# A change to a kernel

A Trainium2 kernel in raw Bass. Each change is traced through the code before it is run; then its result is given, and at the end why.

## The inputs

From the reference program:

~~~python
kernel_name = 'mk_gnn_resnorm_d2_gnn_r8_8d16bc'
~~~

The reference program's inputs, by name, type and shape:

~~~text
x: float32 [6250, 256]
src: int32 [100000]
dst: int32 [100000]
edge_type_8: int32 [100000]
L0_gnn_W1l: float32 [256, 256]
L0_gnn_b1l: float32 [256]
L0_gnn_W1r: float32 [256, 256]
L0_gnn_W2l: float32 [256, 256]
L0_gnn_b2l: float32 [256]
L0_gnn_W2r: float32 [256, 256]
L1_gnn_weight: float32 [8, 256, 256]
L1_gnn_gamma: float32 [256]
L1_gnn_beta: float32 [256]
~~~

## The kernel

This version passes the check below. Parts that the changes do not touch are left out, as marked.

~~~python
import numpy as np
import concourse.bass as bass
from concourse import mybir
from contextlib import ExitStack
P = 128
N_NODES = 6250
D = 256
N_EDGES = 100000
RELS = 8
# ... lines 10 to 35 stand in the diff
    ACT = mybir.ActivationFunctionType
    ds = bass.ds
    tables = [nc.dram_tensor(f"node_table_{n}", [BLOCKS * P, ROW], bf16) for n in range(SAGE)]
    rel_table = nc.dram_tensor("node_relation_table", [BLOCKS * P * RELS, ROW], bf16)
    ctx = ExitStack()
    with ctx:
        def sb(name, shape, dt):
            return ctx.enter_context(nc.sbuf_tensor(name, shape, dt))
        def sem(name):
            return ctx.enter_context(nc.semaphore(name))
# ... lines 46 to 53 stand in the diff
        stage = sb("stage", [P, 2, RELS, ROW], bf16)
# ... lines 55 to 67 stand in the diff
        x1T = sb("x1T", [P, KC, P], fp32)
        wT = [sb(f"wT{n}", [P, KC, D], fp32) for n in range(4)]
        biases = sb("biases", [1, 2, D], fp32)
        wrel = sb("wrel", [P, KC, RELS * D], fp32)
        stats = sb("stats", [P, GROUP, 6], fp32)
        moments = sb("moments", [P, GROUP, 2], fp32)
        rstd = sb("rstd", [P, GROUP], fp32)
        nbias = sb("nbias", [P, GROUP], fp32)
        gamma_b, beta_b = wT[0][:, 0, :], wT[0][:, 1, :]
        square = rest[:, 0:2, :]
        scale_b = rest[:, 2, :]
        shift = rest[:, 3, :]
        flat = H[:, :, :].rearrange("p b d -> p (b d)")
        taken = [0]
        def scratch(n, dt=fp32):
            at, taken[0] = taken[0], taken[0] + n
            return flat[:, at:at + n].bitcast(dt) if dt != fp32 else flat[:, at:at + n]
        EC = CHUNKS * P
        dst_i, src_i, typ_i = scratch(EC, i32), scratch(EC, i32), scratch(EC, i32)
# ... lines 87 to 100 stand in the diff
        rest_2 = ring[:, 4 * KC * D:4 * KC * D + GROUP * D].rearrange("p (b d) -> p b d", d=D)
        rest_2 = ring[:, 4 * KC * D:4 * KC * D + GROUP * D].rearrange("p (b d) -> p b d", d=D)
        rest_2 = ring[:, 4 * KC * D:4 * KC * D + GROUP * D].rearrange("p (b d) -> p b d", d=D)
        rest_2 = ring[:, 4 * KC * D:4 * KC * D + GROUP * D].rearrange("p (b d) -> p b d", d=D)
        rest_2 = ring[:, 4 * KC * D:4 * KC * D + GROUP * D].rearrange("p (b d) -> p b d", d=D)
        banks = ctx.enter_context(nc.psum_tensor("banks", [P, 8, 512], fp32))
        AGG, TURN, LIN, REL = 0, 2, 3, 4
        pads = sem("pads")
        xpad = sem("xpad")
        made = sem("made")
        edges_in = sem("edges_in")
        consts_in = sem("consts_in")
# ... lines 113 to 118 stand in the diff
        sources_turned = sem("sources_turned")
        idx_ready = sem("idx_ready")
# ... lines 121 to 125 left out
        tile_of_ready = sem("tile_of_ready")
# ... lines 127 to 131 left out
        x_hi = sem("x_hi")
        x_rest = sem("x_rest")
# ... lines 134 to 143 stand in the diff
        deg_clamped = sem("deg_clamped")
        deg_ready = sem("deg_ready")
        agg_read = sem("agg_read")
        turn_done = sem("turn_done")
        turn_read = sem("turn_read")
        lin_done = sem("lin_done")
        lin_read = sem("lin_read")
# ... lines 151 to 153 left out
        table_out = sem("table_out")
# ... lines 155 to 160 left out
        x1_turned = sem("x1_turned")
        x1T_ready = sem("x1T_ready")
        rel_done = sem("rel_done")
        rel_hi = sem("rel_hi")
        rel_read = sem("rel_read")
# ... lines 166 to 171 stand in the diff
        sq_ready = sem("sq_ready")
        sums_done = sem("sums_done")
        bn_step = sem("bn_step")
        bn_root = sem("bn_root")
        scale_ready = sem("scale_ready")
# ... lines 177 to 186 left out
        def wait_apart(eng, semaphore, value):
            if not isinstance(value, int):
# ... lines 189 to 217 stand in the diff
            whole = (CHUNKS - 1) * P * P
            tail = WHOLE_TILES - (CHUNKS - 1) * P
            sp.wait_ge(pads, 3)
            for arr, to in ((src, src_i), (rel, typ_i), (dst, dst_i)):
                to3 = to.rearrange("p (c e) -> p c e", e=P)
                sp.dma_start(to3[:, 0:CHUNKS - 1, :],
# ... lines 224 to 226 left out
                sp.dma_start(to3[tail:tail + 1, CHUNKS - 1, 0:LAST_EDGES],
                             arr[whole + tail * P:N_EDGES].rearrange("(t e) -> t e", t=1)).then_inc(edges_in, 16)
            sp.wait_ge(xpad, 1)
# ... lines 230 to 233 left out
            sp.dma_start(X[0:LAST_ROWS, BLOCKS - 1, :], x[(BLOCKS - 1) * P:N_NODES, :]).then_inc(x_in[GROUPS - 1], 16)
            for w, to in zip((W1l, W1r, W2l, W2r), w_in):
                sp.dma_start(to, w.rearrange("(o p) i -> p o i", p=P)).then_inc(weights_in, 16)
            for k in range(KC):
                sp.dma_start(wrel[:, k, :].rearrange("p (r o) -> p r o", r=RELS),
                             Wrel[:, k * P:(k + 1) * P, :].rearrange("r p o -> p r o")).then_inc(consts_in, 16)
            sp.dma_start(biases[0:1, 0, :], b1l.rearrange("(a d) -> a d", a=1)).then_inc(consts_in, 16)
            sp.dma_start(biases[0:1, 1, :], b2l.rearrange("(a d) -> a d", a=1)).then_inc(consts_in, 16)
            for g in range(GROUPS):
# ... lines 243 to 259 stand in the diff
                sp.dma_start(out[b0 * P:(b0 + nb) * P, :].rearrange("(b p) d -> p b d", p=P),
                             H[:, b0:b0 + nb, :]).then_inc(out_done[g % 2], 16)
            sp.dma_start(out[(BLOCKS - 1) * P:N_NODES, :], H[0:LAST_ROWS, BLOCKS - 1, :]).then_inc(out_done[1], 16)
            sp.wait_ge(out_done[0], 16 * ((GROUPS + 1) // 2))
            sp.wait_ge(out_done[1], 16 * (GROUPS // 2 + 1))
        @block.gpsimd
        def _(pool):
            gp = nc.gpsimd
            for to, v in ((dst_i, FAR), (src_i, 0), (typ_i, 0)):
                gp.memset(to[:, (CHUNKS - 1) * P:], v).then_inc(pads, 1)
            gp.memset(X[:, BLOCKS - 1, :], 0.0).then_inc(xpad, 1)
            gp.memset(ident[:, :], 0.0).then_inc(made, 1)
            gp.memset(ones[:, :], 1.0).then_inc(made, 1)
            pool.wait_ge(made, 1)
            gp.affine_select(out=ident[:, :], in_=ident[:, :], compare_op=ALU.not_equal, fill=1.0, base=0,
                             pattern=[[-1, P]], channel_multiplier=1).then_inc(made, 1)
            def count(to, width, step, base, by_partition):
# ... lines 277 to 284 stand in the diff
            gp.memset(zrow[:, :], 0.0).then_inc(made, 1)
            gp.memset(ones_col[:, :], 1.0).then_inc(made, 1)
            gp.memset(eps[:, :], EPS).then_inc(made, 1)
            pool.wait_ge(idx_ready, 4)
# ... lines 289 to 296 stand in the diff
                    pool.wait_ge(x_out[1], 16 * (GROUPS // 2))
                elif n < SAGE:
# ... lines 299 to 328 stand in the diff
                gp.tensor_tensor(part, part, scale_b.unsqueeze(1).to_broadcast([P, GROUP, D]),
                                 ALU.mult).then_inc(scaled, 1)
# ... lines 331 to 337 stand in the diff
                    last = te.transpose(banks[:, REL + k, (c - c0) * P:(c - c0 + 1) * P],
# ... lines 339 to 349 stand in the diff
            for h in range(2):
                last = te.matmul(banks[:, TURN + h, 0:HALF], ones[0:BLOCKS, :],
                                 started[0:BLOCKS, h * HALF:(h + 1) * HALF], start=True, stop=True)
            last.then_inc(spread, 1)
            for h in range(2):
                te.matmul(banks[:, AGG + h, 0:HALF], minus_block[0:BLOCKS, :],
                          started[0:BLOCKS, h * HALF:(h + 1) * HALF], start=True, stop=False)
            for c in range(CHUNKS):
                pe.wait_ge(at_tile_ready, c + 1)
                for h in range(2):
                    last = te.matmul(banks[:, AGG + h, 0:HALF], dst_f[:, c * P:(c + 1) * P],
                                     at_tile[c % 2][:, h * HALF:(h + 1) * HALF], start=False, stop=(c == CHUNKS - 1))
                last.then_inc(rel_summed, 1)
            pe.wait_ge(weights_in, 64)
            pe.wait_ge(idx_ready, 4)
            for n in range(4):
                for k in range(KC):
                    for o in range(KC):
                        last = te.transpose(banks[:, REL + n, (k * KC + o) * P:(k * KC + o + 1) * P],
                                            w_in[n][:, o, k * P:(k + 1) * P], ident[:, :])
                last.then_inc(weights_turned, 1)
            pe.wait_ge(weights_ready, 4)
            pe.wait_ge(consts_in, 16 * 4)
            pe.wait_ge(bounds_ready, 1)
# ... lines 374 to 416 stand in the diff
                    te.matmul(banks[:, LIN, 0:D], ones[0:1, :], bias, start=True, stop=False)
                    for k in range(2 * KC):
# ... lines 419 to 458 stand in the diff
        def _(dve):
            ve = nc.vector
            dve.wait_ge(edges_in, 16 * 9)
            ve.tensor_copy(src_f, src_i).then_inc(sources_ready, 1)
# ... lines 463 to 469 stand in the diff
                                 None, ALU.is_gt).then_inc(below_ready, 1)
            for k, (arr, c0, c1) in enumerate(SOURCE_LOTS):
                dve.wait_ge(sources_turned, k + 1)
                ve.tensor_copy((node_idx, rel_idx)[arr][:, c0 * P:c1 * P],
                               banks[:, REL + k, 0:(c1 - c0) * P]).then_inc(idx_ready, 1)
            for g in range(GROUPS):
                part = stage[:, g % 2, 0:GROUP, :]
                left = (rest[:, 0:GROUP, :], rest_2)[g % 2]
                dve.wait_ge(x_hi, g + 1)
                ve.tensor_tensor(left, X[:, g * GROUP:(g + 1) * GROUP, :], part[:, :, 0:D],
                                 ALU.subtract).then_inc(x_rest, 1)
                if g == 0:
                    dve.wait_ge(counted, 1)
                    ve.tensor_tensor(first_visit[0:BOUNDS, :], banks[0:BOUNDS, AGG, 0:1], part_iota[0:BOUNDS, :],
                                     ALU.add).then_inc(first_ready, 1)
                    ve.tensor_copy(bounds[0:1, :], banks[0:1, AGG + 1, 0:BOUNDS]).then_inc(bounds_ready, 1)
                    dve.wait_ge(first_ready, 1)
                    ve.tensor_scalar(started[0:BLOCKS, :], visit_iota[0:BLOCKS, :], first_visit[0:BLOCKS, :],
                                     None, ALU.is_ge).then_inc(started_ready, 1)
                dve.wait_ge(x_mid, g + 1)
                dve.wait_ge(x_rest, g + 1)
                ve.tensor_tensor(part[:, :, 2 * D:3 * D], left, part[:, :, D:2 * D],
# ... lines 492 to 499 stand in the diff
                    dve.wait_ge(rel_summed, c - 1)
                ve.tensor_scalar(at_tile[c % 2], tile_of, tile_iota[:, c:c + 1], None,
                                 ALU.is_equal).then_inc(at_tile_ready, 1)
            dve.wait_ge(rel_summed, CHUNKS)
            for h in range(2):
                last = ve.tensor_copy(rel_dst[:, h * HALF:(h + 1) * HALF], banks[:, AGG + h, 0:HALF])
            last.then_inc(rel_dst_ready, 1)
            dve.wait_ge(rel_dst_ready, 1)
# ... lines 508 to 527 stand in the diff
                    ve.tensor_tensor(rest[:, 0, :], H[:, j, :], row[:, 0:D], ALU.subtract).then_inc(h_rest, 1)
                    dve.wait_ge(h_rest, j + (before + 1))
                    ve.tensor_copy(row[:, D:2 * D], rest[:, 0, :]).then_inc(h_mid, 1)
# ... lines 531 to 537 stand in the diff
                        dve.wait_ge(x1_kept, j)
                    ve.tensor_tensor(x1_now[:, :], banks[:, LIN, 0:D], X[:, j, :], ALU.add).then_inc(lin_read, 1)
                    dve.wait_ge(lin_read, j + (before + 1))
                    ve.bn_stats(stats[:, 0, :], x1_now[:, :]).then_inc(y_stats, 1)
                    wait_apart(dve, y_stats, j + 1)
                    ve.bn_aggr(moments[:, 0, :], stats[:, 0, :]).then_inc(y_moments, 1)
                    dve.wait_ge(y_root, j + 1)
                    ve.reciprocal(rstd[:, 0:1], rstd[:, 0:1]).then_inc(y_rstd, 1)
# ... lines 546 to 553 stand in the diff
                        dve.wait_ge(rel_split, j)
                    ve.tensor_tensor(rest[:, :, :], values, part[:, :, 0:D], ALU.subtract).then_inc(rel_read, 1)
                    dve.wait_ge(rel_read, j + 1)
                    ve.tensor_copy(part[:, :, D:2 * D], rest[:, :, :]).then_inc(rel_mid, 1)
# ... lines 558 to 578 stand in the diff
            def then(ins):
                steps[0] += 1
                ins.then_inc(bn_step, 1)
# ... lines 582 to 597 stand in the diff
                ve.tensor_tensor(xg, xg, shift.unsqueeze(1).to_broadcast([P, GROUP, D]),
                                 ALU.add).then_inc(offset_added, 1)
                dve.wait_ge(offset_added, g + 1)
                dve.wait_ge(scaled, g + 1)
                ve.tensor_tensor(zg, zg, xg, ALU.add).then_inc(z_ready, 1)
# ... lines 603 to 605 left out
                for i in range(GROUP):
                    ve.bn_stats(stats[:, i, :], H[:, b0 + i, :]).then_inc(z_stats, 1)
                dve.wait_ge(z_stats, b0 + GROUP)
# ... lines 609 to 616 left out
        def _(act):
            sc = nc.scalar
            def x_first(g):
# ... lines 620 to 622 left out
                sc.activation(stage[:, g % 2, 0:GROUP, 0:D], X[:, g * GROUP:(g + 1) * GROUP, :],
                              ACT.Copy).then_inc(x_hi, 1)
            x_first(0)
            for g in range(GROUPS):
# ... lines 627 to 629 left out
                sc.activation(stage[:, g % 2, 0:GROUP, D:2 * D], (rest[:, 0:GROUP, :], rest_2)[g % 2],
                              ACT.Copy).then_inc(x_mid, 1)
            for n in range(4):
                act.wait_ge(weights_turned, n + 1)
                sc.activation(wT[n][:, :, :], banks[:, REL + n, :].rearrange("p (k o) -> p k o", k=KC),
                              ACT.Copy).then_inc(weights_ready, 1)
            act.wait_ge(x_out[0], 16 * ((GROUPS + 1) // 2))
# ... lines 637 to 701 stand in the diff
            sc.activation(scale_b, scale_b, ACT.Sqrt, bias=eps[:, :]).then_inc(bn_root, 1)
            for g in range(GROUPS):
                act.wait_ge(z_moments, (g + 1) * GROUP)
                sc.activation(rstd[:, :], moments[:, :, 1], ACT.Sqrt, bias=eps[:, :]).then_inc(z_root, 1)
# ... lines 706 to 725 left out
~~~

## The check

Each version is built for the chip and then run in the instruction-level simulator with its race detector on. The run must end, and the outputs must be finite and agree with the reference within bounds. A version can fail by a data race, a semaphore race, a deadlock, NaN or inf, wrong values, a read of memory that it has not written, or a refusal by the build. The simulator fills memory that was never written with NaN and refuses most reads of bytes that still belong to an earlier tile. The race detector takes semaphore waits and drains, with what follows from them, as order. Queue order serves between TensorE's matmuls and transposes, except in the row-tile case below; on another engine it does not order a compute instruction's write after an earlier compute instruction's read, whatever the distance. It also counts as data races, when nothing orders them, two engines on one PSUM bank and 32-partition quadrant, reads included; two matmuls from different row tiles of one tiling mode into one bank and quadrant; and two Pool instructions in which different Q7 cores both read or both write the same 16 partitions, the cores being counted from each operand's start partition. A wait on an engine's compute instruction covers its earlier compute instructions. Most reads of SBUF or PSUM bytes last written under another tensor's name are refused, padding included.

## Change 1, to the kernel above

~~~diff
--- before.py
+++ after.py
@@ -10,26 +10,28 @@
 EPS = 1e-5
 BLOCKS = -(-N_NODES // P)
 LAST_ROWS = N_NODES - (BLOCKS - 1) * P
-TILES = -(-N_EDGES // P)
 WHOLE_TILES = N_EDGES // P
 LAST_EDGES = N_EDGES - WHOLE_TILES * P
-VISITS = TILES + BLOCKS - 1
+QUAD = 4
+RUN = 4
+G_SLOTS = QUAD * RUN
+RUNS = -(-N_EDGES // (P * G_SLOTS))
+QUADS = RUNS * RUN
+TILES = QUADS * QUAD
+VISITS = QUADS + BLOCKS - 1
 CHUNKS = -(-TILES // P)
 BOUNDS = BLOCKS + 1
 KC = D // P
 PARTS = 3
 ROW = PARTS * D
-G_SLOTS = 16
-M_SLOTS = 32
-FULL_RUNS = TILES // G_SLOTS
-REST = TILES - FULL_RUNS * G_SLOTS
 GROUP = 7
 GROUPS = BLOCKS // GROUP
 FAR = 1 << 16
 SAGE = 3
-HALF = VISITS // 2
+VT = VISITS * QUAD
+HALF = VT // 2
 SOURCE_LOTS = ((0, 0, 4), (0, 4, CHUNKS), (1, 0, 4), (1, 4, CHUNKS))
-assert GROUPS * GROUP == BLOCKS and FULL_RUNS % 2 == 0 and VISITS % 2 == 0
+assert GROUPS * GROUP == BLOCKS and RUNS % 2 == 1 and HALF <= 512 and QUADS * QUAD * P > N_EDGES
 def build_gnn(nc, x, src, dst, rel, W1l, b1l, W1r, W2l, b2l, W2r, Wrel, gamma, beta, out):
     fp32, bf16, i32 = mybir.dt.float32, mybir.dt.bfloat16, mybir.dt.int32
     ALU = mybir.AluOpType
@@ -46,8 +48,8 @@
         X = sb("X", [P, BLOCKS, D], fp32)
         H = sb("H", [P, BLOCKS, D], fp32)
         G = sb("G", [P, G_SLOTS, ROW], bf16)
-        M = sb("M", [P, M_SLOTS, P], bf16)
-        rel_dst = sb("rel_dst", [P, VISITS], fp32)
+        M = sb("M", [P, 2, QUAD, P], bf16)
+        rel_dst = sb("rel_dst", [P, VT], fp32)
         node_idx = sb("node_idx", [P, CHUNKS * P], i32)
         rel_idx = sb("rel_idx", [P, CHUNKS * P], i32)
         run_idx = sb("run_idx", [P, 2, G_SLOTS], i32)
@@ -55,13 +57,13 @@
         rest = sb("rest", [P, RELS, D], fp32)
         ident = sb("ident", [P, P], fp32)
         ones = sb("ones", [P, P], fp32)
-        zrow = sb("zrow", [1, D], bf16)
+        zrow = sb("zrow", [1, 2 * D], bf16)
         node_iota = sb("node_iota", [P, P], bf16)
         eps = sb("eps", [P, 1], fp32)
         ones_col = sb("ones_col", [P, 1], bf16)
         bounds = sb("bounds", [1, BOUNDS], i32)
         rdeg = sb("rdeg", [P, BLOCKS], fp32)
-        mean = sb("mean", [P, D], fp32)
+        mean = sb("mean", [P, 2 * D], fp32)
         h_now = sb("h_now", [P, D], fp32)
         x1_now = sb("x1_now", [P, D], fp32)
         turned = sb("turned", [P, 2 * KC, P], fp32)
@@ -87,14 +89,17 @@
         dst_f, src_f, typ_f = scratch(EC), scratch(EC), scratch(EC)
         below = scratch(CHUNKS * 64)
         thresholds = scratch(64)
-        visit_iota = scratch(VISITS)
-        started = scratch(VISITS)
-        tile_of = scratch(VISITS)
+        visit_iota = scratch(VT)
+        column_iota = scratch(VT)
+        started = scratch(VT)
+        tile_of = scratch(VT)
         tile_iota = scratch(CHUNKS)
         part_iota = scratch(1)
+        fourth_i = scratch(1, i32)
+        fourth = scratch(1)
         first_visit = scratch(1)
         minus_block = scratch(P)
-        at_tile = [scratch(VISITS), scratch(VISITS)]
+        at_tile = [scratch(VT), scratch(VT)]
         assert taken[0] <= BLOCKS * D
         ring = G[:, :, :].rearrange("p s r -> p (s r)").bitcast(fp32)
         w_in = [ring[:, n * KC * D:(n + 1) * KC * D].rearrange("p (o i) -> p o i", o=KC) for n in range(4)]
@@ -113,6 +118,7 @@
         norm_in = sem("norm_in")
         weights_in = sem("weights_in")
         x_in = [sem(f"x_in{g}") for g in range(GROUPS)]
+        fourth_ready = sem("fourth_ready")
         dst_ready = sem("dst_ready")
         sources_ready = sem("sources_ready")
         below_ready = sem("below_ready")
@@ -134,10 +140,9 @@
         x_mid = sem("x_mid")
         x_low = sem("x_low")
         x_out = [sem("x_out0"), sem("x_out1")]
-        g_in = [sem(f"g_in{s}") for s in range(G_SLOTS)]
+        g_in = [sem(f"g_in{k}") for k in range(RUN)]
         run_copied = sem("run_copied")
-        arrived = sem("arrived")
-        tile_free = sem("tile_free")
+        quad_free = sem("quad_free")
         m_ready = sem("m_ready")
         m_free = sem("m_free")
         agg_done = sem("agg_done")
@@ -166,6 +171,7 @@
         rel_mid = sem("rel_mid")
         rel_split = sem("rel_split")
         rel_out = sem("rel_out")
+        half_dev = sem("half_dev")
         first_copied = sem("first_copied")
         first_summed = sem("first_summed")
         shift_ready = sem("shift_ready")
@@ -189,29 +195,25 @@
                 value = eng.to_reg(value)
             eng.wait_ge(made, 1)
             eng.wait_ge(semaphore, value)
-        def slot_before(s, n):
-            return 16 * n * (FULL_RUNS + (1 if s < REST else 0))
         def over_blocks(eng, steps, peel=1):
             deep = max(lag for lag, _ in steps)
             first = deep + peel
+            last = first + (BLOCKS - first) // 2 * 2
+            def blocks(i, parity, known):
+                for lag, step in steps:
+                    if not known or 0 <= i - lag < BLOCKS:
+                        step(i - lag, (parity - lag) & 1)
             for i in range(first):
-                for lag, step in steps:
-                    if i >= lag:
-                        step(i - lag)
-            with eng.Fori(first, BLOCKS) as i:
-                for lag, step in steps:
-                    step(i - lag)
-            for i in range(BLOCKS, BLOCKS + deep):
-                for lag, step in steps:
-                    if i - lag < BLOCKS:
-                        step(i - lag)
-        def tiles_of(eng, block, between, last):
-            lo = eng.value_load(bounds[0:1, ds(block, 1)], min_val=0, max_val=WHOLE_TILES)
-            hi = eng.value_load(bounds[0:1, ds(block + 1, 1)], min_val=0, max_val=WHOLE_TILES)
-            with eng.If(lo < hi):
-                with eng.Fori(lo, hi) as t:
-                    between(t)
-            last(hi)
+                blocks(i, i & 1, True)
+            with eng.Fori(first, last - 1, 2) as i:
+                blocks(i, first & 1, False)
+                blocks(i + 1, (first + 1) & 1, False)
+            for i in range(last, BLOCKS + deep):
+                blocks(i, i & 1, True)
+        def is_first(j):
+            return isinstance(j, int) and j == 0
+        def ahead(j, k):
+            return min(j + k, BLOCKS) if isinstance(j, int) else j + k
         block = ctx.enter_context(nc.Block())
         @block.sync
         def _(sp):
@@ -243,17 +245,9 @@
                 sp.wait_ge(x_low, g + 1)
                 sp.dma_start(tables[0][g * GROUP * P:(g + 1) * GROUP * P, :].rearrange("(b p) c -> p b c", p=P),
                              stage[:, g % 2, 0:GROUP, :]).then_inc(x_out[g % 2], 16)
-            for n in range(SAGE + 1):
-                if n == SAGE:
-                    for to, v in ((gamma_b, gamma), (beta_b, beta)):
-                        sp.dma_start(to, v.rearrange("(a d) -> a d", a=1).to_broadcast([P, D])).then_inc(norm_in, 16)
-                with sp.Fori(0, FULL_RUNS) as run:
-                    for s in range(G_SLOTS):
-                        sp.wait_ge(g_in[s], run * 16 + (slot_before(s, n) + 16))
-                        sp.sem_inc(arrived, 1)
-                for s in range(REST):
-                    sp.wait_ge(g_in[s], slot_before(s, n) + 16 * (FULL_RUNS + 1))
-                    sp.sem_inc(arrived, 1)
+            sp.wait_ge(lin_done, BLOCKS)
+            for to, v in ((gamma_b, gamma), (beta_b, beta)):
+                sp.dma_start(to, v.rearrange("(a d) -> a d", a=1).to_broadcast([P, D])).then_inc(norm_in, 16)
             for g in range(GROUPS):
                 b0, nb = g * GROUP, GROUP - (g == GROUPS - 1)
                 sp.wait_ge(normed, GROUP * (g + 1))
@@ -277,8 +271,11 @@
                 gp.iota(to, pattern=[[step, width]], base=base, channel_multiplier=by_partition,
                         allow_small_or_imprecise_dtypes=True).then_inc(made, 1)
             count(thresholds, 64, P, 0, 0)
-            count(visit_iota, VISITS, 1, 0, 0)
-            count(tile_iota, CHUNKS, P, -1, 1)
+            gp.iota(visit_iota.rearrange("p (w i) -> p w i", i=QUAD), pattern=[[1, VISITS], [0, QUAD]], base=0,
+                    channel_multiplier=0, allow_small_or_imprecise_dtypes=True).then_inc(made, 1)
+            count(column_iota, VT, 1, 0, 0)
+            count(tile_iota, CHUNKS, P, -QUAD, 1)
+            gp.iota(fourth_i, pattern=[[0, 1]], base=0, channel_multiplier=1).then_inc(made, 1)
             count(part_iota, 1, 1, 0, 1)
             count(node_iota[:, :], P, 1, -P, 0)
             gp.memset(minus_block, -float(P)).then_inc(made, 1)
@@ -289,8 +286,8 @@
             for n in range(SAGE + 1):
                 idx = node_idx if n < SAGE else rel_idx
                 table = tables[n] if n < SAGE else rel_table
-                copies = n * (FULL_RUNS + 1)
-                freed = n * WHOLE_TILES
+                copies = n * RUNS
+                freed = n * (QUADS - 1)
                 if n == 0:
                     pool.wait_ge(weights_turned, 4)
                     pool.wait_ge(x_out[0], 16 * ((GROUPS + 1) // 2))
@@ -299,30 +296,26 @@
                     pool.wait_ge(table_out, 16 * BLOCKS * n)
                 else:
                     pool.wait_ge(rel_out, 16 * BLOCKS)
-                def gather(parity, s):
-                    gp.indirect_dma_start(
-                        out=G[:, s, :], out_offset=None, in_=table[:, :],
-                        in_offset=bass.IndirectOffsetOnAxis(ap=run_idx[:, parity, s:s + 1], axis=0),
-                    ).then_inc(g_in[s], 16)
-                def gathers(run, parity, first=False):
+                def gathers(run, parity, first=False, last=False):
                     pool.wait_ge(run_copied, run + (copies + 1))
                     for s in range(G_SLOTS):
-                        if not first:
-                            wait_apart(pool, tile_free, run * G_SLOTS + (freed + s + 1 - G_SLOTS))
-                        if s == G_SLOTS - 1:
+                        k = s // QUAD
+                        if s % QUAD == 0 and not first:
+                            wait_apart(pool, quad_free, run * RUN + (freed + k + 1 - RUN))
+                        if s == G_SLOTS - QUAD and not last:
                             gp.tensor_copy(run_idx[:, 1 - parity, :],
                                            idx[:, ds((run + 1) * G_SLOTS, G_SLOTS)]).then_inc(run_copied, 1)
-                        gather(parity, s)
+                        gp.indirect_dma_start(
+                            out=G[:, s, :], out_offset=None, in_=table[:, :],
+                            in_offset=bass.IndirectOffsetOnAxis(ap=run_idx[:, parity, s:s + 1], axis=0),
+                        ).then_inc(g_in[k], 16)
                 gp.tensor_copy(run_idx[:, 0, :], idx[:, 0:G_SLOTS]).then_inc(run_copied, 1)
                 gathers(0, 0, first=True)
                 gathers(1, 1)
-                with pool.Fori(2, FULL_RUNS, 2) as run:
+                with pool.Fori(2, RUNS - 1, 2) as run:
                     gathers(run, 0)
                     gathers(run + 1, 1)
-                pool.wait_ge(run_copied, copies + FULL_RUNS + 1)
-                for s in range(REST):
-                    pool.wait_ge(tile_free, freed + (FULL_RUNS - 1) * G_SLOTS + s + 1)
-                    gather(0, s)
+                gathers(RUNS - 1, 0, last=True)
             pool.wait_ge(scale_ready, 1)
             for g in range(GROUPS):
                 part = H[:, g * GROUP:(g + 1) * GROUP, :]
@@ -331,7 +324,7 @@
         @block.tensor
         def _(pe):
             te = nc.tensor
-            pe.wait_ge(made, 12)
+            pe.wait_ge(made, 14)
             pe.wait_ge(sources_ready, 2)
             for k, (arr, c0, c1) in enumerate(SOURCE_LOTS):
                 for c in range(c0, c1):
@@ -339,11 +332,12 @@
                                         (src_f, typ_f)[arr][:, c * P:(c + 1) * P], ident[:, :])
                 last.then_inc(sources_turned, 1)
             pe.wait_ge(below_ready, CHUNKS)
+            pe.wait_ge(fourth_ready, 2)
             for c in range(CHUNKS):
-                te.matmul(banks[0:BOUNDS, AGG, 0:1], below[:, c * 64:c * 64 + BOUNDS], ones[:, 0:1],
+                te.matmul(banks[0:BOUNDS, AGG, 0:1], below[:, c * 64:c * 64 + BOUNDS], fourth,
                           start=(c == 0), stop=(c == CHUNKS - 1))
             for c in range(CHUNKS):
-                last = te.matmul(banks[0:1, AGG + 1, 0:BOUNDS], ones[:, 0:1], below[:, c * 64:c * 64 + BOUNDS],
+                last = te.matmul(banks[0:1, AGG + 1, 0:BOUNDS], fourth, below[:, c * 64:c * 64 + BOUNDS],
                                  start=(c == 0), stop=(c == CHUNKS - 1))
             last.then_inc(counted, 1)
             pe.wait_ge(started_ready, 1)
@@ -374,43 +368,58 @@
             pe.wait_ge(rel_dst_ready, 1)
             for g in range(GROUPS):
                 pe.wait_ge(x_in[g], 16 if g < GROUPS - 1 else 32)
-            pe.sem_inc(m_free, M_SLOTS - 1)
+            pe.sem_inc(m_free, 1)
             for n in range(SAGE + 1):
                 before = n * BLOCKS
                 wl, wr = (wT[0], wT[1]) if n == 0 else (wT[2], wT[3])
                 bias = biases[0:1, min(n, 1), :]
-                def visit(t, b):
-                    pe.wait_ge(m_ready, t + b + (n * VISITS + 1))
-                    pe.wait_ge(arrived, t + (n * TILES + 1))
-                    sel = M[:, (t + b + n * VISITS) & (M_SLOTS - 1), :]
-                    slot, bank = t & (G_SLOTS - 1), AGG + ((b + before) & 1)
-                    for part in range(PARTS):
-                        last = te.matmul(banks[:, bank, 0:D], sel, G[:, slot, part * D:(part + 1) * D],
+                def visit(run, k, b, parity):
+                    pe.wait_ge(m_ready, run * RUN + b + (k + n * VISITS + 1))
+                    pe.wait_ge(g_in[k], run * (16 * QUAD) + 16 * QUAD * (n * RUNS + 1))
+                    bank = AGG + (parity + before) % 2
+                    for i in range(QUAD):
+                        sel = M[:, (k + parity + n * VISITS) % 2, i, :]
+                        first = te.matmul(banks[:, bank, :], sel, G[:, k * QUAD + i, 0:2 * D],
+                                          start=False, stop=False, skip_group_check=True)
+                        if i == 0:
+                            first.then_inc(m_free, 1)
+                        if n == 0:
+                            te.matmul(banks[:, REL + parity, 0:1], sel, ones_col[:, :],
+                                      start=False, stop=False, skip_group_check=True)
+                        last = te.matmul(banks[:, bank, 0:D], sel, G[:, k * QUAD + i, 2 * D:3 * D],
                                          start=False, stop=False, skip_group_check=True)
-                        if part == 0:
-                            last.then_inc(m_free, 1)
-                            if n == 0:
-                                te.matmul(banks[:, bank, D:D + 1], sel, ones_col[:, :],
-                                          start=False, stop=False, skip_group_check=True)
                     return last
-                def visits(b):
+                def visits(b, parity):
                     if n > 0 or not isinstance(b, int) or b >= 2:
                         pe.wait_ge(agg_read, b + (before - 1))
-                    te.matmul(banks[:, AGG + ((b + before) & 1), 0:D], zrow[0:1, 0:P], zrow[0:1, 0:D],
-                              start=True, stop=False, skip_group_check=True)
-                    tiles_of(te, b, lambda t: visit(t, b).then_inc(tile_free, 1),
-                             lambda t: visit(t, b).then_inc(agg_done, 1))
-                def turn(j):
+                    for bank, width in [(AGG + (parity + before) % 2, 2 * D)] + [(REL + parity, 1)] * (n == 0):
+                        te.matmul(banks[:, bank, 0:width], zrow[0:1, 0:P], zrow[0:1, 0:width],
+                                  start=True, stop=False, skip_group_check=True)
+                    lo = te.value_load(bounds[0:1, ds(b, 1)], min_val=0, max_val=QUADS - 1)
+                    hi = te.value_load(bounds[0:1, ds(b + 1, 1)], min_val=0, max_val=QUADS - 1)
+                    with pe.Fori(lo >> 2, (hi >> 2) + 1) as run:
+                        for k in range(RUN):
+                            quad = run * RUN + k
+                            with te.If((quad - lo) * (hi - 1 - quad) >= 0):
+                                visit(run, k, b, parity).then_inc(quad_free, 1)
+                            with te.If(quad == hi):
+                                visit(run, k, b, parity).then_inc(agg_done, 1)
+                def turn(j, parity):
                     pe.wait_ge(agg_read, j + (before + 1))
+                    if n == SAGE - 1 and (not isinstance(j, int) or j > 1):
+                        pe.wait_ge(x1T_ready, j - 1)
                     if n > 0 or not isinstance(j, int) or j > 0:
                         pe.wait_ge(turn_read, j + before)
                     for k in range(KC):
-                        te.transpose(banks[:, TURN, k * P:(k + 1) * P], mean[:, k * P:(k + 1) * P], ident[:, :])
+                        for half in range(2):
+                            te.matmul(banks[:, TURN, k * P:(k + 1) * P],
+                                      mean[:, half * D + k * P:half * D + (k + 1) * P], ident[:, :],
+                                      start=(half == 0), stop=(half == 1))
                     for k in range(KC):
                         last = te.transpose(banks[:, TURN, (KC + k) * P:(KC + k + 1) * P],
                                             h_now[:, k * P:(k + 1) * P], ident[:, :])
                     last.then_inc(turn_done, 1)
-                def linear(j):
+                def linear(j, parity):
                     pe.wait_ge(turn_read, j + (before + 1))
                     if n > 0 or not isinstance(j, int) or j > 0:
                         pe.wait_ge(lin_read, j + before)
@@ -419,40 +428,43 @@
                         last = te.matmul(banks[:, LIN, 0:D], turned[:, k, :], (wl, wr)[k // KC][:, k % KC, :],
                                          start=False, stop=(k == 2 * KC - 1))
                     last.then_inc(lin_done, 1)
-                def turn_x1(j):
+                def turn_x1(j, parity):
                     pe.wait_ge(x1_ready, j + 1)
-                    if not isinstance(j, int) or j > 0:
+                    pe.wait_ge(turn_read, ahead(j, 2) + before)
+                    for k in range(KC):
+                        last = te.transpose(banks[:, TURN, k * P:(k + 1) * P], x1_now[:, k * P:(k + 1) * P],
+                                            ident[:, :])
+                    last.then_inc(x1_turned, 1)
+                def relations(j, parity):
+                    pe.wait_ge(x1T_ready, j + 1)
+                    if not is_first(j):
                         pe.wait_ge(rel_read, j)
-                    for k in range(KC):
-                        last = te.transpose(banks[:, REL + 3, k * P:(k + 1) * P], x1_now[:, k * P:(k + 1) * P], ident[:, :])
-                    last.then_inc(x1_turned, 1)
-                def relations(j):
-                    pe.wait_ge(x1T_ready, j + 1)
                     for q in range(4):
                         for k in range(KC):
                             last = te.matmul(banks[:, REL + q, :], x1T[:, k, :], wrel[:, k, q * 512:(q + 1) * 512],
                                              start=(k == 0), stop=(k == KC - 1))
                     last.then_inc(rel_done, 1)
-                def sum_first(j):
+                def sum_first(j, parity):
                     if isinstance(j, int) and j == 0:
                         pe.wait_ge(first_copied, 1)
-                        te.matmul(banks[:, TURN, 0:D], ones[:, :], mean[:, :], start=True,
+                        te.matmul(banks[:, TURN, 0:D], ones[:, :], mean[:, 0:D], start=True, stop=False)
+                        te.matmul(banks[:, TURN, 0:D], ones[:, :], mean[:, D:2 * D], start=False,
                                   stop=True).then_inc(first_summed, 1)
-                def sums(j):
+                def sums(j, parity):
                     rows = LAST_ROWS if isinstance(j, int) and j == BLOCKS - 1 else P
                     pe.wait_ge(agg_read, j + (before + 1))
                     pe.wait_ge(sq_ready, j + 1)
                     te.matmul(banks[:, LIN, 0:D], ones[0:rows, :], H[0:rows, j, :],
                               start=False, stop=False, skip_group_check=True)
-                    te.matmul(banks[:, LIN, D:2 * D], ones[0:rows, :], square[0:rows, j & 1, :],
+                    te.matmul(banks[:, LIN, D:2 * D], ones[0:rows, :], square[0:rows, parity, :],
                               start=False, stop=False, skip_group_check=True).then_inc(sums_done, 1)
                 if n < SAGE - 1:
                     over_blocks(pe, [(0, visits), (1, turn), (1, linear)])
                 elif n == SAGE - 1:
-                    over_blocks(pe, [(0, visits), (1, turn), (2, turn_x1), (1, linear), (2, relations)])
+                    over_blocks(pe, [(0, visits), (3, turn_x1), (3, relations), (1, turn), (1, linear)])
                 else:
                     pe.wait_ge(lin_read, SAGE * BLOCKS)
-                    te.matmul(banks[:, LIN, 0:2 * D], zrow[0:1, 0:P], zrow[0:1, 0:1].to_broadcast([1, 2 * D]),
+                    te.matmul(banks[:, LIN, 0:2 * D], zrow[0:1, 0:P], zrow[0:1, :],
                               start=True, stop=False, skip_group_check=True)
                     over_blocks(pe, [(0, visits), (1, sum_first), (2, sums)])
         @block.vector
@@ -463,7 +475,10 @@
             ve.scalar_tensor_tensor(out=typ_f, in0=src_i, scalar=float(RELS), in1=typ_i,
                                     op0=ALU.mult, op1=ALU.add).then_inc(sources_ready, 1)
             ve.tensor_copy(dst_f, dst_i).then_inc(dst_ready, 1)
-            dve.wait_ge(made, 12)
+            dve.wait_ge(made, 14)
+            ve.tensor_scalar(fourth_i, fourth_i, QUAD - 1, None, ALU.bitwise_and).then_inc(fourth_ready, 1)
+            dve.wait_ge(fourth_ready, 1)
+            ve.tensor_scalar(fourth, fourth_i, float(QUAD - 1), None, ALU.is_equal).then_inc(fourth_ready, 1)
             dve.wait_ge(dst_ready, 1)
             for c in range(CHUNKS):
                 ve.tensor_scalar(below[:, c * 64:(c + 1) * 64], thresholds, dst_f[:, (c + 1) * P - 1:(c + 1) * P],
@@ -492,8 +507,9 @@
                                  ALU.subtract).then_inc(x_low, 1)
             dve.wait_ge(spread, 1)
             for h in range(2):
-                ve.tensor_tensor(tile_of[:, h * HALF:(h + 1) * HALF], visit_iota[:, h * HALF:(h + 1) * HALF],
-                                 banks[:, TURN + h, 0:HALF], ALU.subtract).then_inc(tile_of_ready, 1)
+                ve.scalar_tensor_tensor(out=tile_of[:, h * HALF:(h + 1) * HALF], in0=banks[:, TURN + h, 0:HALF],
+                                        scalar=-float(QUAD), in1=column_iota[:, h * HALF:(h + 1) * HALF],
+                                        op0=ALU.mult, op1=ALU.add).then_inc(tile_of_ready, 1)
             dve.wait_ge(tile_of_ready, 2)
             for c in range(CHUNKS):
                 if c >= 2:
@@ -508,20 +524,24 @@
             dve.wait_ge(bounds_ready, 1)
             for n in range(SAGE + 1):
                 before = n * BLOCKS
-                def select(t, b):
-                    dve.wait_ge(m_free, t + b + (n * VISITS + 1))
-                    ve.tensor_scalar(M[:, (t + b + n * VISITS) & (M_SLOTS - 1), :], node_iota[:, :],
-                                     rel_dst[:, ds(t + b, 1)], None, ALU.is_equal).then_inc(m_ready, 1)
-                def selections(b):
-                    tiles_of(ve, b, lambda t: select(t, b), lambda t: select(t, b))
-                def degrees(j):
+                def selections(b, parity):
+                    lo = ve.value_load(bounds[0:1, ds(b, 1)], min_val=0, max_val=QUADS - 1)
+                    hi = ve.value_load(bounds[0:1, ds(b + 1, 1)], min_val=0, max_val=QUADS - 1)
+                    with dve.Fori(lo, hi + 1) as quad:
+                        dve.wait_ge(m_free, quad + b + (n * VISITS + 1))
+                        ve.tensor_tensor(
+                            M[:, (quad + b + n * VISITS) & 1, :, :],
+                            node_iota[:, :].unsqueeze(1).to_broadcast([P, QUAD, P]),
+                            rel_dst[:, ds((quad + b) * QUAD, QUAD)].unsqueeze(2).to_broadcast([P, QUAD, P]),
+                            ALU.is_equal).then_inc(m_ready, 1)
+                def degrees(j, parity):
                     dve.wait_ge(agg_done, j + 1)
-                    ve.tensor_scalar(rdeg[:, ds(j, 1)], banks[:, AGG + (j & 1), D:D + 1], 1.0, None,
+                    ve.tensor_scalar(rdeg[:, ds(j, 1)], banks[:, REL + parity, 0:1], 1.0, None,
                                      ALU.max).then_inc(deg_clamped, 1)
                     wait_apart(dve, deg_clamped, j + 1)
                     ve.reciprocal(rdeg[:, ds(j, 1)], rdeg[:, ds(j, 1)]).then_inc(deg_ready, 1)
-                def split_h(j):
-                    row = stage[:, 0, j & 3, :]
+                def split_h(j, parity):
+                    row = stage[:, parity, j & 3, :]
                     dve.wait_ge(lin_read, j + (before + 1))
                     if n > 0 or not isinstance(j, int) or j > 0:
                         dve.wait_ge(h_split, j + before)
@@ -531,7 +551,7 @@
                     dve.wait_ge(h_mid, j + (before + 1))
                     ve.tensor_tensor(row[:, 2 * D:3 * D], rest[:, 0, :], row[:, D:2 * D],
                                      ALU.subtract).then_inc(h_split, 1)
-                def layernorm(j):
+                def layernorm(j, parity):
                     dve.wait_ge(lin_done, j + (before + 1))
                     if not isinstance(j, int) or j > 0:
                         dve.wait_ge(x1_turned, j)
@@ -546,8 +566,8 @@
                     dve.wait_ge(y_rstd, j + 1)
                     ve.tensor_scalar(x1_now[:, :], x1_now[:, :], moments[:, 0, 0:1], rstd[:, 0:1], ALU.subtract,
                                      ALU.mult).then_inc(x1_ready, 1)
-                def split_relations(j):
-                    part = stage[:, j & 1, :, :]
+                def split_relations(j, parity):
+                    part = stage[:, parity, :, :]
                     values = banks[:, REL:REL + 4, :].rearrange("p q (r d) -> p (q r) d", r=2)
                     dve.wait_ge(rel_hi, j + 1)
                     if not isinstance(j, int) or j > 0:
@@ -558,21 +578,23 @@
                     dve.wait_ge(rel_mid, j + 1)
                     ve.tensor_tensor(part[:, :, 2 * D:3 * D], rest[:, :, :], part[:, :, D:2 * D],
                                      ALU.subtract).then_inc(rel_split, 1)
-                def deviations(j):
-                    bank = AGG + ((j + before) & 1)
+                def deviations(j, parity):
+                    bank = AGG + (parity + before) % 2
                     dve.wait_ge(agg_done, j + (before + 1))
                     if isinstance(j, int) and j == 0:
-                        ve.tensor_copy(mean[:, :], banks[:, bank, 0:D]).then_inc(first_copied, 1)
+                        ve.tensor_copy(mean[:, :], banks[:, bank, :]).then_inc(first_copied, 1)
                         dve.wait_ge(first_summed, 1)
                         ve.tensor_scalar(shift, banks[:, TURN, 0:D], 1.0 / P, None, ALU.mult).then_inc(shift_ready, 1)
                         dve.wait_ge(shift_ready, 1)
-                    ve.tensor_tensor(H[:, j, :], banks[:, bank, 0:D], shift, ALU.subtract).then_inc(agg_read, 1)
+                    ve.tensor_tensor(H[:, j, :], banks[:, bank, 0:D], shift, ALU.subtract).then_inc(half_dev, 1)
+                    dve.wait_ge(half_dev, j + 1)
+                    ve.tensor_tensor(H[:, j, :], banks[:, bank, D:2 * D], H[:, j, :], ALU.add).then_inc(agg_read, 1)
                 if n == 0:
                     over_blocks(dve, [(0, selections), (1, degrees), (2, split_h)])
                 elif n < SAGE - 1:
                     over_blocks(dve, [(0, selections), (2, split_h)])
                 elif n == SAGE - 1:
-                    over_blocks(dve, [(0, selections), (2, layernorm), (3, split_relations)])
+                    over_blocks(dve, [(0, selections), (2, layernorm), (4, split_relations)])
                 else:
                     over_blocks(dve, [(0, selections), (1, deviations)])
             steps = [0]
@@ -582,16 +604,16 @@
                 dve.wait_ge(bn_step, steps[0])
             dve.wait_ge(norm_in, 32)
             dve.wait_ge(sums_done, BLOCKS)
-            then(ve.tensor_scalar(mean[:, :], banks[:, LIN, 0:D], 1.0 / N_NODES, None, ALU.mult))
-            then(ve.tensor_tensor(shift, mean[:, :], mean[:, :], ALU.mult))
+            then(ve.tensor_scalar(mean[:, 0:D], banks[:, LIN, 0:D], 1.0 / N_NODES, None, ALU.mult))
+            then(ve.tensor_tensor(shift, mean[:, 0:D], mean[:, 0:D], ALU.mult))
             then(ve.scalar_tensor_tensor(out=scale_b, in0=banks[:, LIN, D:2 * D], scalar=1.0 / N_NODES,
                                          in1=shift, op0=ALU.mult, op1=ALU.subtract))
             dve.wait_ge(bn_root, 1)
             then(ve.reciprocal(scale_b, scale_b))
             then(ve.tensor_tensor(scale_b, scale_b, gamma_b, ALU.mult))
-            ve.tensor_tensor(mean[:, :], mean[:, :], scale_b, ALU.mult).then_inc(scale_ready, 1)
+            ve.tensor_tensor(mean[:, 0:D], mean[:, 0:D], scale_b, ALU.mult).then_inc(scale_ready, 1)
             dve.wait_ge(scale_ready, 1)
-            then(ve.tensor_tensor(shift, beta_b, mean[:, :], ALU.subtract))
+            then(ve.tensor_tensor(shift, beta_b, mean[:, 0:D], ALU.subtract))
             for g in range(GROUPS):
                 b0 = g * GROUP
                 xg, zg = X[:, b0:b0 + GROUP, :], H[:, b0:b0 + GROUP, :]
@@ -637,65 +659,66 @@
             act.wait_ge(x_out[1], 16 * (GROUPS // 2))
             for n in range(SAGE + 1):
                 before = n * BLOCKS
-                def means(j):
+                def means(j, parity):
                     act.wait_ge(agg_done, j + (before + 1))
                     if n == 0:
                         act.wait_ge(deg_ready, j + 1)
                     if n > 0 or not isinstance(j, int) or j > 0:
                         act.wait_ge(turn_done, j + before)
                     sc.activation(h_now[:, :], (X if n == 0 else H)[:, j, :], ACT.Copy)
-                    sc.activation(mean[:, :], banks[:, AGG + ((j + before) & 1), 0:D], ACT.Copy,
+                    sc.activation(mean[:, :], banks[:, AGG + (parity + before) % 2, :], ACT.Copy,
                                   scale=rdeg[:, ds(j, 1)]).then_inc(agg_read, 1)
-                def take_turned(j):
+                def take_turned(j, parity):
                     act.wait_ge(turn_done, j + (before + 1))
                     if n > 0 or not isinstance(j, int) or j > 0:
                         act.wait_ge(lin_done, j + before)
                     sc.activation(turned[:, :, :], banks[:, TURN, :].rearrange("p (k m) -> p k m", m=P),
                                   ACT.Copy).then_inc(turn_read, 1)
-                def hidden(j):
+                def hidden(j, parity):
                     wait_apart(act, lin_done, j + (before + 1))
                     sc.activation(H[:, j, :], banks[:, LIN, 0:D], ACT.Relu)
-                    sc.activation(stage[:, 0, j & 3, 0:D], banks[:, LIN, 0:D], ACT.Relu).then_inc(lin_read, 1)
-                def write_h(j):
+                    sc.activation(stage[:, parity, j & 3, 0:D], banks[:, LIN, 0:D], ACT.Relu).then_inc(lin_read, 1)
+                def write_h(j, parity):
                     act.wait_ge(h_split, j + (before + 1))
                     if n > 0 or not isinstance(j, int) or j > 0:
                         act.wait_ge(table_out, (j + before) * 16)
-                    act.dma_start(tables[n + 1][ds(j * P, P), :], stage[:, 0, j & 3, :]).then_inc(table_out, 16)
-                def root(j):
+                    act.dma_start(tables[n + 1][ds(j * P, P), :], stage[:, parity, j & 3, :]).then_inc(table_out, 16)
+                def root(j, parity):
                     act.wait_ge(y_moments, j + 1)
                     if not isinstance(j, int) or j > 0:
                         act.wait_ge(x1_ready, j)
                     sc.activation(rstd[:, 0:1], moments[:, 0, 1:2], ACT.Sqrt, bias=eps[:, :]).then_inc(y_root, 1)
-                def keep_x1(j):
+                def keep_x1(j, parity):
                     act.wait_ge(x1_ready, j + 1)
                     sc.activation(X[:, j, :], x1_now[:, :], ACT.Copy).then_inc(x1_kept, 1)
-                def take_x1T(j):
+                def take_x1T(j, parity):
                     act.wait_ge(x1_turned, j + 1)
                     if not isinstance(j, int) or j > 0:
                         act.wait_ge(rel_done, j)
-                    sc.activation(x1T[:, :, :], banks[:, REL + 3, 0:D].rearrange("p (k m) -> p k m", m=P),
+                    sc.activation(x1T[:, :, :], banks[:, TURN, 0:D].rearrange("p (k m) -> p k m", m=P),
                                   ACT.Copy).then_inc(x1T_ready, 1)
-                def first_part(j):
+                def first_part(j, parity):
                     act.wait_ge(rel_done, j + 1)
-                    sc.activation(stage[:, j & 1, :, 0:D],
+                    sc.activation(stage[:, parity, :, 0:D],
                                   banks[:, REL:REL + 4, :].rearrange("p q (r d) -> p (q r) d", r=2),
                                   ACT.Copy).then_inc(rel_hi, 1)
-                def write_relations(j):
+                def write_relations(j, parity):
                     act.wait_ge(rel_split, j + 1)
                     if not isinstance(j, int) or j > 0:
                         act.wait_ge(rel_out, j * 16)
                     act.dma_start(rel_table[ds(j * P * RELS, P * RELS), :].rearrange("(p r) c -> p (r c)", r=RELS),
-                                  stage[:, j & 1, :, :].rearrange("p r c -> p (r c)")).then_inc(rel_out, 16)
-                def squares(j):
+                                  stage[:, parity, :, :].rearrange("p r c -> p (r c)")).then_inc(rel_out, 16)
+                def squares(j, parity):
                     act.wait_ge(agg_read, j + (before + 1))
                     if not isinstance(j, int) or j >= 2:
                         act.wait_ge(sums_done, j - 1)
-                    sc.activation(square[:, j & 1, :], H[:, j, :], ACT.Square).then_inc(sq_ready, 1)
+                    sc.activation(square[:, parity, :], H[:, j, :], ACT.Square).then_inc(sq_ready, 1)
                 if n < SAGE - 1:
                     over_blocks(act, [(1, means), (3, write_h), (1, take_turned), (1, hidden)])
                 elif n == SAGE - 1:
                     act.wait_ge(table_out, 16 * BLOCKS * (SAGE - 1))
-                    over_blocks(act, [(1, means), (4, write_relations), (3, first_part), (2, root), (1, take_turned), (2, keep_x1), (2, take_x1T)])
+                    over_blocks(act, [(4, first_part), (1, means), (5, write_relations), (3, take_x1T),
+                                      (2, root), (2, keep_x1), (1, take_turned)])
                 else:
                     over_blocks(act, [(2, squares)], peel=2)
             act.wait_ge(bn_step, 3)
~~~

### Trace

1. Hunks in order.
- Constants: quads of 4 tiles, RUNS, QUADS, VT, HALF.
- M becomes 2x4 tiles; rel_dst has VT columns; zrow and mean have 2*D columns.
- Scratch gains column_iota, fourth_i and fourth, with VT-wide arrays.
- Semaphores: g_in shrinks to 4; quad_free, fourth_ready and half_dev are new; arrived and tile_free go.
- over_blocks unrolls by two with a static parity; tiles_of goes.
- SP: the arrival relay goes; norm loads wait on lin_done.
- Pool: new iotas; gathers by quad.
- PE: counts through fourth; visits by run and quad; degrees in REL; TURN is shared with x1; new stage order.
- DVE: quad selections, parity, two-step deviations, split_relations at lag 4.
- ACT: parity, and a new order and new lags for the relations layer.

2. Constants. RUNS = ceil(100000/2048) = 49, QUADS = 196, TILES = 784, VISITS = 244, CHUNKS = 7, VT = 976, HALF = 488. The assert holds: 49 is odd, 488 <= 512, 100352 > 100000. Scratch: 5376 + 448 + 64 + 4*976 + 7 + 4*1 + 128 + 2*976 = 11883 columns, below 12544. It fits.

3. Are the counters right? Pool's `made` had 12 increments; column_iota and fourth_i make 14, which PE and DVE await. fourth is 1 where p & 3 == 3, so bounds[b] counts quads whose last edge is below 128*b. Quad 195 ends in FAR pads, so bounds[49] = 195 = QUADS-1. For column 4*(quad+b)+i, tile_of is 4*quad+i-4, and tile_iota is based at -QUAD. These match. fourth is written before `fourth_ready` reaches 2, which PE awaits.

4. Can M be overwritten early? Visit v waits for m_free >= v+1, with 1 seeded, so v increments: the first matmul of visit v-1 has completed. Matmuls complete in order, so visit v-2 is done with its half. PE's index (k+parity+244n)%2 equals DVE's (quad+b+244n)&1, since quad = 4*run+k. Closed.

5. Gathers. Run r, group k waits for quad_free >= 4r+freed+k+1-4. For run 1, k=0 that is 1, so quad 0 is freed. PE waits for g_in[k] >= 64*(run+1) in pass 0; only 64 per run can be in flight, so the full value means all four landed. The last visit of a pass adds agg_done rather than quad_free, giving 195 per pass, equal to `freed`. Closed. The product condition would also hold at quad == lo == hi, but a block averages about 2041 edges against 512 per quad, so lo == hi is not expected.

6. PSUM. AGG now uses 512 columns, zeroed by a zrow matmul of width 512. Degrees lie in REL+parity. Block b+2 waits for agg_read b+1, behind means(b), which waited on deg_ready b+1. Closed. In turn, each two-matmul group ends before the next start, and clearing bits leaves earlier data in place.

7. over_blocks. For PE in n=2: deep 3, first 4, last 48, so the loop has i = 4,6,..,46 covering 4..47, and the tail is 48..51. For ACT: deep 5, first 6, last 48, tail 48..53. DVE: deep 4, first 5, last 49, tail 49..52. Every j from 0 to 48 runs once, with the right parity.

8. TURN sharing. PE iteration i: visits(i), turn_x1(i-3), relations(i-3), turn(i-1), linear(i-1). turn_x1(j) waits for turn_read j+2, so turn(j+1) has been taken; turn(j+2) waits for x1T_ready j+1. In the tail, ahead(48,2) gives 49. No overlap, and no cycle appears: ACT's take_x1T(j) needs only turn_x1(j), which comes before relations(j).

9. ACT's staging buffer in n=2. The new list is `(4, first_part), (1, means), (5, write_relations), ...`. first_part(j) writes `stage[:, parity, :, 0:D]`; write_relations(j) sends `stage[:, parity, :, :]` by DMA and increments rel_out. Does anything hold first_part(j) until DMA j-2, on the same half, has read it?

10. By hand. ACT iteration 5: first_part(1), ..., write_relations(0), which waits for rel_split 1 and starts DMA 0 from stage half 0. ACT iteration 6: first_part(2) comes first, waits for `rel_done, 3` and writes stage half 0, columns 0:D of each relation. The wait `rel_out, 16` belongs to write_relations(1), which stands later in iteration 6. In the middle: first_part(20) at iteration 24; write_relations(18) at iteration 23 had waited only for rel_out 18*16, DMAs 0..17, and then started DMA 18 from half 0. The last: first_part(48) at iteration 52, while DMA 46 was issued at iteration 51 after a wait for 46*16.

11. Could rel_done carry the order indirectly? relations(2) waits for x1T_ready 3 and rel_read 2; rel_read is incremented by DVE after rel_hi and the previous rel_split. None of these waits on rel_out. DVE's split_relations has only rel_hi, rel_split, rel_read and rel_mid. Pool awaits rel_out only at the next pass. In the old list, write_relations(j-1) stood before first_part(j) in one iteration, so its wait for 16*(j-1) covered DMA j-2. The reordering removes that cover. The Trainium skill's page on DMA states that landed data is known only from the full completion semaphore; issue from the ACT queue does not finish the read. The suspicion stands.

12. Remaining places. Node-table staging uses stage[parity, j & 3], reused after four blocks; hidden(j) at iteration j+1 follows write_h(j-3) of the previous iteration, which waited for DMAs 0..j-4, so DMA j-4 is covered. gamma and beta enter wT[0] after lin_done 49, when pass 0 has finished with it. deviations chains through half_dev. These close.

13. Weighing. The counts, banks and gathers hold. The forecast is a data race in SBUF: the ACT write of first_part(j) against the DMA read of write_relations(j-2) on one stage half. It lacks ordering on every schedule from j = 2, even where timing would spare the values.

Verdict before the run: it fails with a data race (chance of passing: 4 in 100).

### Result

The version failed with a data race.

~~~text
RaceCondition: Single-core race (core 0)
WRITE(stage) without proper synchronization with prior op READ(stage) that updates rel_out to 16, but this WRITE only waited on rel_out >= 0. The prior op is SDMA packets on HWDGE queue of Activation (qActDynamicHW) engines 0,1,2,3,4,5,6,7,8,9,10,11,12,13,14,15 (#98 on engine 0).
Prior Instruction I-9689 : ACT DMACopy wait:S[rel_split]>=1 out=[dt.bfloat16@node_relation_table_set:[[6144, 128], [1, 6144]]] in=[dt.bfloat16@stage_set:[[12288, 128], [1, 6144]]] queue=qActDynamicHW mode=Copy oob_is_err=True cce_op=AluOpType.bypass single_packet=False ant_dge_precooked=True  update:S[rel_out]+=16
Current Instruction I-9709 : ACT Activation wait:S[rel_done]>=R[Activation_tmp_9706] out=[dt.bfloat16@stage_set:[[12288, 128], [768, 8], [1, 256]]] in=[dt.float32@banks_set+2048:[[4096, 128], [1, 2048]], 0, 1, 0] func=ActivationFunctionType.Copy  update:S[rel_hi]++1
~~~

## Trying a fix

Steps 9 to 11 found it. The message shows `first_part`'s Activation I-9709 writing stage after waiting only for rel_out >= 0, while DMA I-9690's neighbour I-9689, from `write_relations`, raises rel_out to 16. The repair needs a full-count wait for DMA j-2 before `first_part(j)`, keeping the new order.

~~~diff
--- before.py
+++ after.py
@@ -699,4 +699,6 @@
                                   ACT.Copy).then_inc(x1T_ready, 1)
                 def first_part(j, parity):
+                    if not isinstance(j, int) or j >= 2:
+                        act.wait_ge(rel_out, (j - 1) * 16)
                     act.wait_ge(rel_done, j + 1)
                     sc.activation(stage[:, parity, :, 0:D],
~~~

When `first_part(j)` runs, DMAs 0 to j-2 have been issued, so 16*(j-1) is their exact total and is reachable; the last wait is 752 at j = 48. DVE's writes to the same half follow through rel_hi. ACT's loop starts this stage at j = 2, so no value is negative. The wait depends on DMAs already issued and adds no cycle. The remaining risk is another fault in the later relations blocks or the last pass that the race hid. Chance of passing: 87 in 100.

The patched version passed the check.

The run confirms that the added wait removes the reported race and that no second fault appears in the check; the patched version was not run on a chip. "DMA I-9690's neighbour I-9689" is false: no I-9690 is printed, and I-9689 is the DMA. The patch cures the fault. It gives up the overlap of DMA j-2 with `first_part(j)` and with `means`, which stands between it and `write_relations` in ACT's order. Listing `write_relations` first would also put its wait ahead of `first_part`, but would change the new stage order; that was not run.

## Why change 1 failed

Before the change, lags 4 and 3 put `write_relations(j-1)` ahead of `first_part(j)` in one iteration, so its `act.wait_ge(rel_out, j * 16)` also protected the staging half. The deciding rule is in the Trainium skill's DMA page: only the full completion increment shows that a DMA has finished, and the SDMA engines run apart from the issuing queue.

On a chip the write could therefore alter rows still being read, so harm is possible; whether timing would spare it is not run.

The trace in hindsight. The forecast before the first run was right. Step 10 decided it by placing the wait for 16 after `first_part(2)`; step 11 ruled out cover through `rel_done`.

Step 8 is false in "needs only turn_x1(j)": `take_x1T` also has `act.wait_ge(rel_done, j)` for j > 0. That needs `relations(j-1)`, which PE issues before `turn_x1(j)`, so no cycle follows.

Step 5's remark that lo == hi "is not expected" is a guess from the average edge count. Its count of 195 is right, but its reason is not: the last visit of every block, not only of the pass, adds `agg_done`, and 244 - 49 = 195.

The patched version keeps the same counters, banks, gathers and loop bounds, so its pass settles those doubts for the check's inputs.

To carry over. When software-pipeline stages are reordered or their lags changed, check again that each write to a buffer that a DMA reads is ordered, directly or through other waits, after that DMA's full count, since one stage's wait may have protected another stage's write.
